# A change to a kernel

A Trainium2 kernel in raw Bass. Each change is traced through the code before it is run; then its result is given, and at the end why.

## The inputs

From the reference program:

~~~python
kernel_name = 'mk_conv_seq_d4_conv_nchw64_r4_4caf64'
~~~

The reference program's inputs, by name, type and shape:

~~~text
x: float32 [8, 16, 64, 64]
L0_conv_gn_w: float32 [16]
L0_conv_gn_b: float32 [16]
L0_conv_gate_w: float32 [16, 16]
L0_conv_gate_b: float32 [16]
L0_conv_upd_w: float32 [16, 16]
L0_conv_upd_b: float32 [16]
L1_conv_w1: float32 [96, 16]
L1_conv_g1: float32 [96]
L1_conv_b1: float32 [96]
L1_conv_m1: float32 [96]
L1_conv_v1: float32 [96]
L1_conv_wd: float32 [96, 1, 3, 3]
L1_conv_g2: float32 [96]
L1_conv_b2: float32 [96]
L1_conv_m2: float32 [96]
L1_conv_v2: float32 [96]
L1_conv_we: float32 [8, 16, 96]
L1_conv_g3: float32 [16]
L1_conv_b3: float32 [16]
L1_conv_m3: float32 [16]
L1_conv_v3: float32 [16]
L1_conv_wr: float32 [8, 16]
L1_conv_br: float32 [8]
L2_conv_w1: float32 [16, 16, 3, 3]
L2_conv_b1: float32 [16]
L2_conv_ow1: float32 [18, 16, 3, 3]
L2_conv_ob1: float32 [18]
L2_conv_g1: float32 [16]
L2_conv_be1: float32 [16]
L2_conv_w2: float32 [16, 16, 3, 3]
L2_conv_b2: float32 [16]
L2_conv_ow2: float32 [18, 16, 3, 3]
L2_conv_ob2: float32 [18]
L2_conv_g2: float32 [16]
L2_conv_be2: float32 [16]
L3_conv_centers1: float32 [16, 144]
L3_conv_gamma1: float32 [16]
L3_conv_beta1: float32 [16]
L3_conv_centers2: float32 [16, 144]
L3_conv_gamma2: float32 [16]
L3_conv_beta2: float32 [16]
~~~

## The kernel

This version passes the check below. Parts that the changes do not touch are left out, as marked.

~~~python
from contextlib import ExitStack
import numpy as np
import concourse.bass as bass
from concourse import mybir
F32 = mybir.dt.float32
I32 = mybir.dt.int32
BF16 = mybir.dt.bfloat16
ALU = mybir.AluOpType
ACT = mybir.ActivationFunctionType
AX = mybir.AxisListType
P = 128
B, C, H, W = 8, 16, 64, 64
N = H * W
CH = 512
NCH = N // CH
PIECE = N // 4
CR = CH // W
HID, NT = 96, B * 96 // P
Q = 32
NG3 = HID // Q
NGRP = B * NG3
E = 8
K = 9
PW = W + 2
PADN = PW * PW
XW = W + 4
XN = XW * XW
BLK = 16
BR = H // BLK
BPX = BR * W
QW = 16
NBK = 6
X0 = [0, 11, 22, 33, 44, 54]
WB = [11, 11, 10]
NU = len(WB)
HALO = 3
XQ = W + 2 * HALO
SLOTS = 4
NB = H // SLOTS
KR = K * SLOTS
ER = KR + 3
TW = 22
SX = W // 2
NM = NB // 2
GR = 2 * SLOTS
MROWS = GR + 2
KP = 16
ZROWS = 12
NCHUNK = NB // 2
CHUNKS = [(8 * c + 1 if c else 0, min(8 * c + 9, H)) for c in range(NCHUNK)]
CHUNK_ROWS = 9
XLIM, YLIM, XMID = 1.5, 1.0, 0.5
EPS = 1e-5
D2_EPS = 1e-12
REACH = 67
SPAN = REACH + 1
NG = 5
VEC = {}
# ... lines 59 to 65 left out
NVEC = sum(w for _, w in VEC.values())
WREP = {}
for name, width in [("gate", C), ("upd", C), ("wr", E),
                    ("cw0", K * C), ("cw1", K * C), ("dt0", K * C),
                    ("dt1", K * C), ("cn0", K * C), ("cn1", K * C), ("we", NG3 * E * C)]:
    WREP[name] = (sum(w for _, w in WREP.values()), width)
NWREP = sum(w for _, w in WREP.values())
TENSOR_HALVES = ((0, 0), (0, 1), (1, 0), (2, 0), (2, 1), (3, 0), (4, 0), (5, 0), (4, 1))
VECTOR_HALVES = ((1, 1), (3, 1), (5, 1))
BLOCKS = (((1, 0), (1, 1)), ((2, 0), (2, 1)), ((3, 0),), ((3, 1),), ((4, 0),), ((4, 1), (5, 0)), ((5, 1),), (), ())
ROUTE_STEP = 2
FIRST_TAP, SECOND_TAP = 3, 6
CONST = {}
# ... lines 79 to 82 left out
NCONST = sum(w for _, w in CONST.values())
# ... lines 84 to 86 left out
    def put(name, value):
        o, w = CONST[name]
        c[:, o:o + w] = value
# ... lines 90 to 99 left out
    first = np.array(X0)[np.searchsorted(X0, x, side="right") - 1]
    tap = p % KP
# ... lines 102 to 112 left out
def build(nc, x, const, entries, vectors, weights, offset_weights, hidden_weights, out):
    with ExitStack() as ctx:
        SIZE = 53200
        arena = ctx.enter_context(nc.sbuf_tensor("arena", [P, SIZE], F32))
        taken = [0]
        def place(width, at=None):
            if at is None:
                at = taken[0]
                taken[0] += width
            assert at + width <= SIZE, (at, width)
            return at
        def ap(at, dims, p0=0, pn=P):
            return bass.AP(arena, at + p0 * SIZE, [[SIZE, pn]] + [list(d) for d in dims])
        def cols(at, n, p0=0, pn=P):
            return ap(at, [[1, n]], p0, pn)
        CON = place(NCONST)
        VE = place(NVEC)
        WR = place(NWREP)
        def con(name, i=0, n=None):
            o, w = CONST[name]
            return cols(CON + o + i, w if n is None else n)
        def vec(name, i=0, n=1, pn=P):
            o, _ = VEC[name]
            return cols(VE + o + i, n, 0, pn)
        SMALL = place(800)
        small_at = [SMALL]
        def small(n):
            small_at[0] += n
            assert small_at[0] <= SMALL + 800
            return small_at[0] - n
        MATS = place(2 * P + NT * P + NGRP * Q + NT * K * Q)
        W_GATE, W_UPD, W_HID = MATS, MATS + P, MATS + 2 * P
        W_OUT = W_HID + NT * P
        W_WIDE = place(4 * Q)
        W_DIAG = W_OUT + NGRP * Q
        W_XS, W_WR = W_GATE, W_UPD
        W_GATE_X, W_UPD_X = W_DIAG, W_DIAG + P
        W_CONV = [MATS, W_DIAG]
        W_S64 = [W_OUT, W_DIAG + 2 * K * Q]
        assert 2 * K * Q <= (2 + NT) * P and K * 64 <= NGRP * Q and 2 * K * Q + K * 64 <= NT * K * Q
        BIG = taken[0]
        T_HID = [place(N) for _ in range(NT)]
        T_PAD = [place(PADN) for _ in range(4)]
        XIN = place(N)
        INS = ER * W
        GS = ER * TW
        RING = 3
        IN = BIG
        INK = 2 * KR * W
        IN_AT = (IN, IN + 2 * INS, IN + 2 * INS + INK)
        assert (NB - 1) % 3 == 0
        G = IN_AT[2] + INK
        YA = G + RING * 3 * GS
        XA = YA + N
        assert T_PAD[0] <= XA and XA + XN <= T_PAD[3]
        SAMP = XA + XN
        SPAR = 2 * GR * K * SX
        SR = GR * K * SX
        SE = SAMP + 2 * SPAR
        ZB = SE + 2 * 3 * SX
        ZROW = NBK * 64
        ZC = ZB + ZROWS * ZROW
        ZCB = CHUNK_ROWS * C
        ZCS = NBK * ZCB
        place(0, ZC + 2 * ZCS)
        XT = SAMP
        RAW = YA
        D1 = SAMP + SPAR
        NATS = 4 * CH
        assert 8 * CH <= SPAR and 2 * NATS <= min(N, SPAR)
        PROJ = T_PAD[3] + PADN - 2 * CH
        xt_d = nc.dram_tensor("columns", [2, XQ, 4, H, C], F32, kind="Internal").ap()
        off_d = nc.dram_tensor("offsets", [2, B * KP, H, W], F32, kind="Internal").ap()
        batch_d = nc.dram_tensor("offsets_by_batch", [B, NB, 2 * INS], F32, kind="Internal").ap()
        flag_d = nc.dram_tensor("reach", [P, 8], F32, kind="Internal").ap()
        psum = ctx.enter_context(nc.psum_tensor("psum", [P, 8, CH], F32))
        def ps(bank, off, n, pn=P):
            return psum[0:pn, bank, off:off + n]
        def ps_q(quadrant, bank):
            return psum[quadrant * Q:(quadrant + 1) * Q, bank, 0:CH]
        def ps_t(half, bank, off, n):
            return psum[half * 64:(half + 1) * 64, bank, off:off + n]
        def ap_ps(bank, dims, off=0):
            return bass.AP(psum, bank * CH + off, [[8 * CH, P]] + [list(d) for d in dims])
        def sem(name):
            return ctx.enter_context(nc.semaphore(name))
# ... lines 199 to 204 left out
        s_w0, s_hw, s_wo = sem("gate_weights_ready"), sem("hidden_weights_loaded"), sem("out_weights_ready")
        s_xr0, s_xr1 = [sem("pair_0_spread_0"), sem("pair_0_spread_1")], [sem("pair_1_spread_0"), sem("pair_1_spread_1")]
        s_xr2, s_xr3 = sem("pair_2_spread"), sem("pair_3_spread")
        s_dvd = sem("depthwise_halves_by_vector")
        s_woz = sem("out_weights_cleared")
        s_lz, s_gb, s_lb = sem("scan_resets_written"), sem("layer0_biases_ready"), sem("layer0_bias_products_ready")
        s_gate, s_upd = sem("gate_products_ready"), sem("update_products_ready")
# ... lines 212 to 220 left out
        s_clip = sem("hidden_halves_clipped")
# ... lines 222 to 224 left out
        s_proj, s_projn = sem("projection_ready"), sem("projection_normed")
# ... lines 226 to 254 left out
        def conv_bank(m):
            return 4 if m % 2 == 0 else 0
        HALF = N // 2
        HALF_ROWS = H // 2 + 2
        def dw_bank(step):
            return 0 if (len(TENSOR_HALVES) - 1 - step) % 2 == 0 else 4
        def blocks_before(step):
            return 2 + sum(len(blocks) for blocks in BLOCKS[:step])
        XR = T_HID[4]
        WIDE = [(t, pair, half) for t, half in VECTOR_HALVES for pair in range(4)
                if any(n // (2 * NG3) == pair for n in range(4 * t, 4 * t + 4))]
        assert len(WIDE) == 4
        def spread_pair(pair, half):
            return XR + (2 * pair + half) * CH
        STAT, MV, GV, NC_ = small(6 * NCH), small(4), small(4), small(4)
        ROUT, ROUTL = small(B * E), small(B * E)
        BN = small(3 * NT)
        B2Q = small(2 * NG3)
        GB, GBN, UB = small(1), small(1), small(1)
        NBV = 2 * NT + 1 + NG3
        BV = small(NBV)
        BT2 = small(NT)
        S3, B3 = small(1), small(1)
        WDS = small(NT * K)
        XS = small(1)
        FM = small(4 * 4 * 8)
        FMAX = small(8)
        OB = small(2)
        OBQ = small(4)
        COUNT = small(1)
        ENTRY = small(6)
        LAST = small(1)
        C2 = small(2)
        T0, T1, T2, T3, T4, T5 = T_HID
        FSEL, FW = IN_AT[2], IN_AT[2] + P
        FO = FW + P
        FN = FO + 2 * BPX
        FTY, FTX, FROW, FACC = (FN + (2 + i) * BPX for i in range(4))
        FSUM = G
        FCONV = FSUM + 2 * K
        assert FACC + BPX <= G and FCONV + 2 * K * P <= YA
        FALL = IN_AT[1]
        FKEY = FALL + P * 8
        FHIT = FKEY + K * BLK
        FATTR = FHIT + K * BLK
        FREACH = FATTR + 6 * K * BLK
        FNUMBER = FREACH + 2 * K * BLK
        FTAP = FNUMBER + K * BLK
        assert FNUMBER + 5 * K * BLK <= IN_AT[2]
        REGION = 2 * CR
        RP = REGION + 2
        PAIRN = RP * PW
# ... lines 307 to 312 left out
        W_DT = [place(K * P, SAMP), place(K * P, SAMP + K * P)]
        JUNK = SAMP + 2 * K * P
        def xa_rows(ch):
            return ap(XA + (ch * CR + 2) * XW + 2, [[XW, CR], [1, W]])
        def pad_rows(buf, row, col):
            return ap(buf + row * PW + col, [[PW, CR], [1, W]])
        def loaded(eng, at, low, high):
            return eng.value_load(cols(at, 1, 0, 1).bitcast(I32), min_val=low, max_val=high)
        def in_rows(n):
            return ER if n in (0, NB - 1) else KR
        def in_at(n, axis):
            return IN_AT[n % 3] + axis * in_rows(n) * W
        def in_count(L, n):
            return 64 * ((NB + 2 - n % 3) // 3 * L + n // 3 + 1)
        def arranged(L, n):
            return 32 * ((14 if n % 4 in (0, 3) else 12) * L + 3 * (n // 4 + 1) + (2 if n % 4 == 0 or n == NB - 1 else 0))
        def g_at(unit, d):
            return G + (unit % RING * 3 + d) * GS
        def z_at(row, blk):
            return ZB + (row - 1) % ZROWS * ZROW + blk * 64
        def fresh_rows(n):
            return (0 if n == 0 else SLOTS * n + 1), min(SLOTS * n + SLOTS + 1, H)
        def window_rows(n):
            first, end = fresh_rows(n)
            c = next(c for c, (a, b) in enumerate(CHUNKS) if a <= first < b)
            return c, ((0, 1), (1, end)) if n == 0 else ((first, end),)
        def spread_views(c, a, b, i):
            return (ap(z_at(a, 0) + i * C, [[64, NBK], [ZROW, b - a], [1, C]]),
                    ap(ZC + c % 2 * ZCS + (a - CHUNKS[c][0]) * C, [[ZCB, NBK], [C, b - a], [1, C]]))
        def spread_part(eng, c, a, b, i):
            return eng.tensor_scalar(*spread_views(c, a, b, i), con("image4", i, 1), None, ALU.mult)
        def row_parts(bank, s, rho, y, rows):
            return ((ap(YA + y * W + WB[0] * s, [[W, rows], [TW, 2], [1, WB[0]]]),
                     ap_ps(bank, [[SX, rows], [WB[0], 2], [1, WB[0]]], rho * SX)),
                    (ap(YA + y * W + 2 * TW + WB[2] * s, [[W, rows], [1, WB[2]]]),
                     ap_ps(bank, [[SX, rows], [1, WB[2]]], rho * SX + 2 * WB[0])))
        UNITS = NB * NU
        @block.sync
        def _(sp):
# ... lines 352 to 360 left out
            for first in (0, W + HALO):
                for r in range(2):
                    sp.dma_start(bass.AP(xt_d.tensor, (r * XQ + first) * 4 * H * C, [[H * C, 4 * HALO], [1, H * C]]),
                                 cols(T_PAD[3], H * C, 0, 4 * HALO)).then_inc(s_zp, 16)
            for pair in (0, 2):
                for ch in range(NCH):
                    sp.wait_ge(s_xsum, ch + 1)
                    sp.dma_start(cols(spread_pair(pair, ch // 4), CH, Q * (ch % 4), Q),
                                 cols(XIN + ch * CH, CH, Q * pair, Q)
                                 ).then_inc(s_xr0[ch // 4] if pair == 0 else s_xr2, 16)
            def store_offsets(L, m):
                sp.wait_ge(s_d1, 4 * L + m + 1)
                for axis in range(2):
                    for h in range(2):
                        sp.dma_start(bass.AP(off_d.tensor, axis * B * KP * N + (2 * m + h) * CH,
                                             [[N, 2 * KP], [2 * KP * N, 4], [1, CH]]),
                                     ap(D1 + m % 2 * NATS, [[CH, 4], [1, CH]], 64 * axis + Q * h, Q)
                                     ).then_inc(s_ds[m], 16)
            def arrange_batch(L, n):
                sp.wait_ge(s_ds[min(SLOTS * n + SLOTS, H - 1) // BLK], 64 * (L + 1))
                if n >= 4:
                    sp.wait_ge(s_u, NB * L + n - 3)
                elif L == 1:
                    sp.wait_ge(s_u, NB)
                def taps(ky, at, step, row, rows):
                    for axis in range(2):
                        sp.dma_start(bass.AP(batch_d.tensor, (2 * n * ER + axis * in_rows(n)) * W + at,
                                             [[2 * NB * INS, B], [step, 3], [1, rows * W]]),
                                     bass.AP(off_d.tensor, (axis * B * KP + 3 * (ky + 1)) * N + row * W,
                                             [[KP * N, B], [N, 3], [1, rows * W]])).then_inc(s_ar[n % 4], 16)
# ... lines 391 to 404 left out
            sp.dma_start(cols(W_CONV[0], 2 * K * Q), offset_weights[0, :, 0:2 * K * Q]).then_inc(s_wc, 16)
            sp.wait_ge(s_proj, NCH)
            sp.dma_start(cols(W_S64[0], K * 64), offset_weights[0, :, 2 * K * Q:]).then_inc(s_ws, 16)
            for L in range(2):
# ... lines 409 to 436 left out
        def _(dve):
            v = nc.vector
            count = [0]
            def link(ins):
                count[0] += 1
                ins.then_inc(s_v, 1)
                dve.wait_ge(s_v, count[0])
            def chunk_stats(src, ch):
                return v.bn_stats(cols(STAT + 6 * ch, 6), cols(src + ch * CH, CH))
            def channel_stats(shift=None):
                link(v.bn_aggr(cols(MV, 2), cols(STAT, 6 * NCH)))
                if shift is not None:
                    link(v.tensor_tensor(cols(MV, 1), cols(MV, 1), shift, ALU.add))
                v.scalar_tensor_tensor(cols(MV + 1, 1), cols(MV, 1), cols(MV, 1), cols(MV + 1, 1), ALU.mult,
                                       ALU.add).then_inc(s_stat, 1)
            def norm_coefficients(n, count_, gamma, beta, shift=None):
# ... lines 453 to 462 left out
                link(v.tensor_tensor(cols(NC_ + 3, 1), cols(GV, 1), cols(NC_, 1), ALU.mult))
                v.tensor_tensor(cols(NC_ + 1, 1), beta, cols(NC_ + 3, 1), ALU.subtract).then_inc(s_coef, 1)
            for ch in range(NCH):
                if ch % 2 == 0:
# ... lines 467 to 477 left out
            def by_image(at, name, width):
                o, _ = CONST["same_image"]
                return v.tensor_tensor(ap(at, [[width, B], [1, width]]),
                                       ap(WR + WREP[name][0], [[0, B], [1, width]]),
                                       ap(CON + o, [[C, B], [0, width]]), ALU.mult)
# ... lines 483 to 503 left out
            link(v.tensor_tensor(cols(BN + NT, NT), vec("b1", 0, NT), cols(BN + NT, NT), ALU.subtract))
            link(v.tensor_tensor(cols(B2Q, NG3), vec("b2q", 0, NG3), cols(B2Q, NG3), ALU.subtract))
            link(v.tensor_tensor(cols(B3, 1), vec("b3"), cols(B3, 1), ALU.subtract))
            link(v.tensor_tensor(cols(BT2, NT), vec("m2", 0, NT), cols(BN + 2 * NT, NT), ALU.mult))
            link(v.tensor_tensor(cols(BT2, NT), vec("b2", 0, NT), cols(BT2, NT), ALU.subtract))
            v.tensor_tensor(ap(WDS, [[K, NT], [1, K]]), ap(VE + VEC["wd"][0], [[K, NT], [1, K]]),
                            ap(BN + 2 * NT, [[1, NT], [0, K]]), ALU.mult).then_inc(s_bnc, 1)
            dve.wait_ge(s_gb, 1)
            dve.wait_ge(s_lz, 1)
# ... lines 513 to 538 left out
            for t in range(NT):
                v.tensor_tensor(ap(W_DIAG + t * K * Q, [[Q, K], [1, Q]]),
                                ap(CON + CONST["ident_q"][0], [[0, K], [1, Q]]),
                                ap(WDS + t * K, [[1, K], [0, Q]]), ALU.mult).then_inc(s_diag, 1)
            def clip_hidden(t, half):
                first, end = (0, HALF_ROWS) if half == 0 else (HALF_ROWS, PW)
                dve.wait_ge(s_relu, NCH * t + (5 if half == 0 else NCH))
                part = cols(T_PAD[t % 4] + first * PW, (end - first) * PW)
                v.tensor_scalar(part, part, 6.0, None, ALU.min).then_inc(s_clip, 1)
            def clip_depthwise(step):
                t, half = TENSOR_HALVES[step]
                dve.wait_ge(s_dwa, 4 * step + 4)
                part = cols(T_HID[t] + half * HALF, HALF)
                v.tensor_scalar(part, part, 6.0, None, ALU.min).then_inc(s_hid, 1)
            def depthwise(t, half, first, end):
                if first == 0:
                    dve.wait_ge(s_clip, 2 * t + 2)
                acc = ap(T_HID[t] + half * HALF, [[W, H // 2], [1, W]])
                for k in range(first, end):
                    tap = ap(T_PAD[t % 4] + (half * H // 2 + k // 3) * PW + k % 3, [[PW, H // 2], [1, W]])
                    weight = cols(WDS + t * K + k, 1)
                    if k == 0:
                        link(v.tensor_scalar(acc, tap, weight, cols(BT2 + t, 1), ALU.mult, ALU.add))
                    else:
                        link(v.scalar_tensor_tensor(acc, tap, weight, acc, ALU.mult, ALU.add))
                if end == K:
                    v.tensor_scalar(acc, acc, 0.0, 6.0, ALU.max, ALU.min).then_inc(s_dvd, 1)
            def pool_channels():
                dve.wait_ge(s_xsum, NCH)
                link(v.tensor_reduce(cols(XS, 1), cols(XIN, N), AX.X, ALU.add))
                v.tensor_tensor(ap(W_WR, [[E, B], [1, E]]), ap(WR + WREP["wr"][0], [[0, B], [1, E]]),
                                ap(CON + CONST["same_image"][0], [[C, B], [0, E]]), ALU.mult)
                v.tensor_copy(cols(W_XS, P), ap(XS, [[0, P]])).then_inc(s_pool_w, 1)
            def bias_route():
                dve.wait_ge(s_route, 1)
                v.scalar_tensor_tensor(ap(ROUTL, [[E, B], [1, E]]),
                                       ap_ps(dw_bank(ROUTE_STEP + 1), [[E, B], [1, E]]), 1.0 / N,
                                       ap(VE + VEC["br"][0], [[0, B], [1, E]]), ALU.mult, ALU.add).then_inc(s_rl, 1)
            def mix_experts():
                dve.wait_ge(s_rsig, 1)
                mixed = T_HID[5]
                for g_ in range(NG3):
                    ins = v.tensor_tensor(ap(mixed + g_ * B * E * C, [[E * C, B], [C, E], [1, C]]),
                                          ap(WR + WREP["we"][0] + g_ * E * C, [[0, B], [C, E], [1, C]]),
                                          ap(ROUT, [[E, B], [1, E], [0, C]]), ALU.mult)
                link(ins)
                dve.wait_ge(s_woz, 1)
                for g_ in range(NG3):
                    for odd in range(2):
                        ins = v.tensor_reduce(ap(W_OUT + (NG3 * odd + g_) * Q + odd * C, [[2 * NG3 * Q, B // 2], [1, C]]),
                                              ap(mixed + (g_ * B + odd) * E * C, [[2 * E * C, B // 2], [1, C], [C, E]]),
                                              AX.X, ALU.add)
                link(ins)
                for part, n in [(part, n) for part, (t, pair, _) in enumerate(WIDE) for n in range(4 * t, 4 * t + 4)
                                if n // (2 * NG3) == pair]:
                    ins = v.tensor_copy(cols(W_WIDE + part * Q, Q, Q * (n % 4), Q), cols(W_OUT + n * Q, Q, Q * (n % 4), Q))
                ins.then_inc(s_wo, 1)
            clip_hidden(0, 0)
            clip_hidden(0, 1)
            pool_channels()
            clip_hidden(1, 0)
            clip_hidden(1, 1)
            depthwise(1, 1, 0, 2)
            clip_depthwise(0)
            depthwise(1, 1, 2, 4)
            clip_hidden(2, 0)
            depthwise(1, 1, 4, 6)
            clip_hidden(2, 1)
            bias_route()
            depthwise(1, 1, 6, 8)
            clip_depthwise(1)
            depthwise(1, 1, 8, K)
            clip_hidden(3, 0)
            mix_experts()
            clip_depthwise(2)
            clip_hidden(3, 1)
            depthwise(3, 1, 0, 2)
            clip_depthwise(3)
            depthwise(3, 1, 2, 4)
            clip_hidden(4, 0)
            depthwise(3, 1, 4, 6)
            clip_depthwise(4)
            depthwise(3, 1, 6, 8)
            clip_hidden(4, 1)
            depthwise(3, 1, 8, K)
            clip_hidden(5, 0)
            clip_depthwise(5)
            clip_hidden(5, 1)
            depthwise(5, 1, 0, 3)
            clip_depthwise(6)
            depthwise(5, 1, 3, 7)
            clip_depthwise(7)
            depthwise(5, 1, 7, K)
            clip_depthwise(8)
            dve.wait_ge(s_dw, 4 * len(TENSOR_HALVES))
            v.memset(cols(XA, 2 * XW + 2), 0.0)
            v.memset(ap(XA + 3 * XW - 2, [[XW, H], [1, 4]]), 0.0)
# ... lines 636 to 640 left out
            def copy_columns(L, g_):
                dve.wait_ge(s_tp, 8 * L + g_ + 1)
                v.tensor_copy(ap(XT + 4 * g_ * C, [[C, 4], [H // 2 * C, B], [1, C]]),
                              ap_ps(g_, [[P, 4], [C, B], [1, C]])).then_inc(s_xtv, 1)
            def bound_offsets(L, m):
                dve.wait_ge(s_cve, 16 * L + 4 * m + 4)
                if m >= 2:
                    dve.wait_ge(s_ds[m - 2], 64 * (L + 1))
                raw, d1 = RAW + m % 2 * NATS, D1 + m % 2 * NATS
                link(v.tensor_scalar(cols(d1, NATS), cols(raw, NATS), con("minus_limit"), con("limit"), ALU.max,
                                     ALU.min))
                v.tensor_tensor(ap(d1, [[W, 4 * 8], [1, W]], 0, 64), ap(d1, [[W, 4 * 8], [1, W]], 0, 64),
                                ap(CON + CONST["ramp"][0], [[0, 4 * 8], [1, W]], 0, 64), ALU.add).then_inc(s_d1, 1)
            def reach(L, m):
                ins = v.tensor_reduce(cols(FM + m * 32, 32), ap(RAW + m % 2 * NATS, [[W, 32], [1, W]]), AX.X, ALU.max,
                                      apply_absolute_value=True)
                ins.then_inc(s_red, 1)
                if m == 3:
                    dve.wait_ge(s_red, 4 * (L + 1))
                    v.tensor_reduce(cols(FMAX, 8), ap(FM, [[1, 8], [8, 16]]), AX.X, ALU.max).then_inc(s_am, 1)
            def batch(L, n):
                rows = in_rows(n)
# ... lines 663 to 665 left out
                for u in range(NU):
# ... lines 667 to 671 left out
                    v.scalar_tensor_tensor(term(1), term(1), 1.0, part(tx), ALU.subtract, ALU.mult)
                    v.scalar_tensor_tensor(term(2), part(ty), 0.0, part(tx), ALU.min, ALU.mult).then_inc(s_g, 1)
                    if u == 1 and 1 <= n < NB - 1:
                        spread_windows(L, n + 1)
            def spread_windows(L, n):
                c, parts = window_rows(n)
                dve.wait_ge(s_zc[c % 2], 64 * (NCHUNK // 2 * L + c // 2 + 1))
                dve.wait_ge(s_un, UNITS * L + NU * max(n - 1, 0))
                for a, b in parts:
                    for i in range(2):
                        ins = spread_part(v, c, a, b, i)
                ins.then_inc(s_zv, 1)
            def add_shared_rows(L, j):
                dve.wait_ge(s_yc, NM * L + j + 1)
                for s in range(2):
                    for own, new in row_parts(4 + 2 * (j % 2) + s, s, 0, GR * j - 1, 2):
                        ins = v.tensor_tensor(own, own, new, ALU.add)
                ins.then_inc(s_yd, 1)
            def far_link(ins, last=False):
                ins.then_inc(s_fc, 1)
                if last:
                    dve.wait_ge(s_fc, dve.snap(far_chain) + 1)
                dve.reg_add(far_chain, far_chain, 1)
                if not last:
                    dve.wait_ge(s_fc, dve.snap(far_chain))
# ... lines 697 to 700 left out
            def far_block(L):
# ... lines 702 to 744 left out
                def tent_before_relu(dst, off, i):
                    far_link(v.tensor_scalar(cols(dst, BPX), cols(off, BPX), -1.0, step_at(i + 1), ALU.mult, ALU.add))
                    far_link(v.scalar_tensor_tensor(cols(dst, BPX), cols(off, BPX), step_at(i - 1), cols(dst, BPX),
                                                    ALU.subtract, ALU.min))
                far_link(v.memset(cols(FACC, BPX), 0.0), last=True)
                def row_of_neighbours(at_, j, first, end, sign):
                    tent_before_relu(FTY, at_, j)
                    far_link(v.tensor_scalar(cols(FTY, BPX), cols(FTY, BPX), 0.0, None, ALU.max))
# ... lines 753 to 796 left out
            def far_samples(L, many):
                with dve.If(many > 0):
                    with dve.Fori(0, many):
                        far_block(L)
            def distance_weights(L):
                o = WR + WREP[f"dt{L}"][0]
                link(v.tensor_scalar(cols(o, K * C), cols(o, K * C), -2.0, None, ALU.mult))
                v.tensor_tensor(ap(W_DT[L], [[P, K], [C, B], [1, C]]), ap(o, [[C, K], [0, B], [1, C]]),
                                ap(CON + CONST["same_image"][0], [[0, K], [C, B], [0, C]]),
                                ALU.mult).then_inc(s_dw3, 1)
                link(v.tensor_tensor_reduce(cols(JUNK, K * C), cols(WR + WREP[f"cn{L}"][0], K * C),
                                            cols(WR + WREP[f"cn{L}"][0], K * C), 1.0, 0.0, ALU.mult, ALU.add,
                                            cols(C2 + L, 1)))
# ... lines 810 to 846 left out
            def distance(L):
# ... lines 848 to 856 left out
                for c in range(2):
                    for i in range(4):
                        dve.wait_ge(s_dp, NCH * L + 4 * c + i + 1)
                        v.tensor_scalar(cols(D3 + (2 * i + c) * CH, CH), ps(4 * c + i, 0, CH), cols(C2 + L, 1), D2_EPS,
                                        ALU.add, ALU.max).then_inc(s_d2, 1)
                    for i in range(4):
                        dve.wait_ge(s_dist, NCH * L + 4 * c + i + 1)
# ... lines 864 to 869 left out
            def copy_lower_borders():
                dve.wait_ge(s_hp, 2)
                for j in range(3):
                    ins = v.tensor_copy(ap(XP3 + (RP - 1) * PW + 1, [[PAIRN, 4], [1, W]], Q * j, Q),
                                        psum[Q * j:Q * (j + 1), 4 + j + 1, 4 * W:8 * W].rearrange(
                                            "p (i w) -> p i w", w=W))
                ins.then_inc(s_hv, 1)
# ... lines 877 to 887 left out
        def _(act):
            a = nc.scalar
            def deviation(n):
                act.wait_ge(s_var, n + 1)
                a.activation(cols(GV + 3, 1), cols(GV + 2, 1), ACT.Sqrt).then_inc(s_std, 1)
# ... lines 893 to 912 left out
            def hidden(t, half, bank):
                if t == 3:
                    act.wait_ge(s_zp, 64)
                if t >= 4:
                    act.wait_ge(s_dw, 4 + 4 * max(step for step, part in enumerate(TENSOR_HALVES) if part[0] == t - 4))
                    act.wait_ge(s_dvd, sum(part[0] <= t - 4 for part in VECTOR_HALVES))
                for i in range(4):
                    ch = 4 * half + i
                    act.wait_ge(s_c1, NCH * t + ch + 1)
                    a.activation(pad_rows(T_PAD[t % 4], ch * CR + 1, 1), ap_ps(bank + i, [[W, CR], [1, W]]),
                                 ACT.Relu, bias=cols(BN + NT + t, 1), scale=cols(BN + t, 1)).then_inc(s_relu, 1)
            def depthwise_relu(step):
                t, half = TENSOR_HALVES[step]
                for i in range(4):
                    act.wait_ge(s_dw, 4 * step + i + 1)
                    if t == NT - 1:
                        act.wait_ge(s_wo, 1)
                    a.activation(cols(T_HID[t] + half * HALF + i * CH, CH), ps(dw_bank(step) + i, 0, CH), ACT.Relu,
                                 bias=cols(B2Q + (4 * t + i) % NG3, 1)).then_inc(s_dwa, 1)
            hidden(0, 0, dw_bank(0))
            hidden(0, 1, dw_bank(1))
# ... lines 934 to 940 left out
            for ch in range(NCH):
                act.wait_ge(s_proj, ch + 1)
                if ch >= 2:
                    act.wait_ge(s_xa, ch - 1)
                a.activation(cols(PROJ + (ch % 2) * CH, CH), ps((ch + 4) % 8, 0, CH), ACT.Identity, bias=cols(B3, 1),
                             scale=cols(S3, 1)).then_inc(s_projn, 1)
            def copy_columns(L, g_):
                act.wait_ge(s_tp, 8 * L + g_ + 1)
                a.activation(ap(XT + 4 * g_ * C, [[C, 4], [H // 2 * C, B], [1, C]]),
                             ap_ps(g_, [[P, 4], [C, B], [1, C]]), ACT.Copy).then_inc(s_xta, 1)
            def copy_offsets(L, m):
                if m >= 2:
                    act.wait_ge(s_red, 4 * L + m - 1)
                    act.wait_ge(s_d1, 4 * L + m - 1)
                for i in range(4):
                    act.wait_ge(s_cv, 16 * L + 4 * m + i + 1)
                    a.activation(cols(RAW + m % 2 * NATS + i * CH, CH), ps(conv_bank(m) + i, 0, CH), ACT.Identity,
                                 bias=cols(OB + L, 1)).then_inc(s_cve, 1)
            def spread_windows(L, n):
                c, parts = window_rows(n)
                act.wait_ge(s_zc[c % 2], 64 * (NCHUNK // 2 * L + c // 2 + 1))
                act.wait_ge(s_un, UNITS * L + NU * max(n - 1, 0))
                for a, b in parts:
                    for i in (2, 3):
                        ins = nc.scalar.activation(*spread_views(c, a, b, i), ACT.Copy, scale=con("image4", i, 1))
                ins.then_inc(s_za, 1)
            def distances(L, n):
                act.wait_ge(s_in[n % 3], in_count(L, n))
                tx = cols(in_at(n, 0), in_rows(n) * W)
                a.activation(tx, tx, ACT.Abs, bias=con("minus_q")).then_inc(s_u, 1)
            def y_terms(L, unit):
                n, u = divmod(unit, NU)
                if unit >= RING:
                    act.wait_ge(s_un, UNITS * L + unit - RING + 1)
                part = ap(in_at(n, 1) + u * TW, [[W, in_rows(n)], [1, 2 * WB[u]]])
                term = lambda d: ap(g_at(unit, d), [[TW, in_rows(n)], [1, 2 * WB[u]]])
                a.activation(term(0), part, ACT.Copy, scale=-1.0)
                a.activation(term(1), part, ACT.Abs).then_inc(s_nd, 1)
            def copy_samples(L, unit):
                n, u = divmod(unit, NU)
# ... lines 981 to 992 left out
            def copy_rows(L, j):
                rho = 1 if j == 0 else 2
                y = GR * j - 1 + rho
                act.wait_ge(s_ct, NM * L + j + 1)
                for s in range(2):
                    for own, new in row_parts(4 + 2 * (j % 2) + s, s, rho, y, min(GR * j + GR + 1, H) - y):
                        ins = a.activation(own, new, ACT.Copy)
                ins.then_inc(s_yc, 1)
# ... lines 1001 to 1071 left out
        def _(pe):
            t_ = nc.tensor
            def group_sums(n, mask):
                pe.wait_ge(s_stat, n + 1)
                t_.matmul(ps(0, 0, 2), con(mask), cols(MV, 2), start=True, stop=True).then_inc(s_grp, 1)
            pe.wait_ge(s_const, 16)
            group_sums(0, "same_pair")
            pe.wait_ge(s_w0, 2)
            pe.wait_ge(s_coef, 1)
            t_.matmul(ps(7, 0, 1), cols(W_GATE, P), cols(NC_ + 1, 1), start=True, stop=True)
            t_.matmul(ps(7, 1, 1), cols(W_UPD, P), cols(NC_ + 1, 1), start=True, stop=True).then_inc(s_lb, 1)
            pe.wait_ge(s_w0, 4)
            for ch in range(NCH):
                if ch >= 4:
                    pe.wait_ge(s_g_act, ch - 3)
                t_.matmul(ps(ch % 4, 0, CH), cols(W_GATE_X, P), cols(XIN + ch * CH, CH), start=True,
                          stop=True).then_inc(s_gate, 1)
                if ch == 3:
                    pe.wait_ge(s_gb, 1)
                if ch >= 4:
                    pe.wait_ge(s_blend, ch - 3)
                t_.matmul(ps(4 + ch % 4, 0, CH), cols(W_UPD_X, P), cols(XIN + ch * CH, CH), start=True,
                          stop=True).then_inc(s_upd, 1)
            pe.wait_ge(s_blend, NCH)
            pe.wait_ge(s_hw, 16)
            pe.wait_ge(s_g_act, NCH)
            def first_hidden():
                for ch in range(NCH):
                    pe.wait_ge(s_xsum, ch + 1)
                    t_.matmul(ps(dw_bank(ch // 4) + ch % 4, 0, CH), cols(W_HID, P), cols(XIN + ch * CH, CH), start=True,
                              stop=True).then_inc(s_c1, 1)
            def hidden(t, half, bank):
                pe.wait_ge(s_relu, 4 * (2 * t + half))
# ... lines 1105 to 1116 left out
            def route(bank):
                pe.wait_ge(s_pool_w, 1)
                t_.matmul(ps(bank, 0, B * E), cols(W_XS, P), cols(W_WR, B * E), start=True, stop=True).then_inc(s_route, 1)
            def depthwise(step):
                t, half = TENSOR_HALVES[step]
                if step >= 2:
                    pe.wait_ge(s_dwa, 4 * (step - 1))
                if step >= 1:
                    pe.wait_ge(s_relu, 4 * blocks_before(step))
                pe.wait_ge(s_clip, 2 * t + half + 1)
                pending = list(BLOCKS[step])
                for k in range(K):
                    if k == FIRST_TAP:
                        if step >= 1:
                            pe.wait_ge(s_dwa, 4 * step)
                        if step == ROUTE_STEP:
                            route(dw_bank(step + 1))
                    if k == SECOND_TAP and step == ROUTE_STEP:
                        pe.wait_ge(s_rl, 1)
                    if pending and k == (SECOND_TAP if step == ROUTE_STEP or len(pending) < len(BLOCKS[step]) else FIRST_TAP):
                        hidden(*pending.pop(0), dw_bank(step + 1))
                    for i in range(4):
                        for j in range(4):
                            row = (4 * half + j) * CR + k // 3
                            ins = t_.matmul(ps_q(j, dw_bank(step) + i), cols(W_DIAG + (t * K + k) * Q, Q, Q * i, Q),
                                            ap(T_PAD[t % 4] + row * PW + k % 3, [[PW, CR], [1, W]], Q * i, Q),
                                            start=(k == 0), stop=(k == K - 1))
                            if k == K - 1 and j == 3:
                                ins.then_inc(s_dw, 1)
            def project(half):
                mine = [[n for n in range(2 * NG3 * pair, 2 * NG3 * (pair + 1)) if (n // 4, half) not in VECTOR_HALVES]
                        for pair in range(4)]
                wide = [(part, t, pair) for part, (t, pair, half_) in enumerate(WIDE) if half_ == half]
                for m in range(2 * NG3):
                    for j in range(4):
                        for pair in range(4):
                            n = 2 * NG3 * pair + m
                            if n not in mine[pair]:
                                continue
                            t, i = divmod(n, 4)
                            ins = t_.matmul(ps_q(pair, 4 * (1 - half) + j), cols(W_OUT + n * Q, Q, Q * j, Q),
                                            cols(T_HID[t] + half * HALF + i * CH, CH, Q * j, Q), start=(n == mine[pair][0]),
                                            stop=(not wide and m == 2 * NG3 - 1))
                        if m == 2 * NG3 - 1 and not wide:
                            ins.then_inc(s_proj, 1)
                if wide:
                    pe.wait_ge(s_dvd, len(VECTOR_HALVES))
                    for j in range(4):
                        for part, t, pair in wide:
                            ins = t_.matmul(ps_q(pair, 4 * (1 - half) + j), cols(W_WIDE + part * Q, Q),
                                            cols(T_HID[t] + half * HALF + j * CH, CH), start=False, stop=True)
                        ins.then_inc(s_proj, 1)
            first_hidden()
            pe.wait_ge(s_diag, NT)
            for step in range(len(TENSOR_HALVES)):
                depthwise(step)
            pe.wait_ge(s_wo, 1)
            for half in range(2):
                pe.wait_ge(s_hid, 1 + max(step for step, part in enumerate(TENSOR_HALVES) if part[1] == half))
                project(half)
            far_done = pe.alloc_register("far_done_by_tensor")
            pe.reg_mov(far_done, 0)
            for L in range(2):
                def convolve(m):
                    pe.wait_ge(s_xa, NCH * L + max(min(2 * m + 3, NCH), 4))
                    for t in range(K):
                        for i in range(4):
# ... lines 1184 to 1192 left out
                def turn_columns(g_):
                    for r in range(4 * g_, 4 * g_ + 4):
                        for half in range(2):
                            ins = t_.matmul(ps_t(half, g_, r % 4 * P, P), cols(XA + (half * H // 2 + r + 2) * XW + 2, W),
                                            con("ident"), start=True, stop=True)
                    ins.then_inc(s_tp, 1)
                def sample(unit):
# ... lines 1200 to 1224 left out
                    ins.then_inc(s_un, 1)
                def contract(j, first=0, end=K):
                    if first == 0:
                        pe.wait_ge(s_se, UNITS * L + 2 * NU * (j + 1))
# ... lines 1229 to 1271 left out
                def far_block():
# ... lines 1273 to 1285 left out
                    pe.wait_ge(s_rs, pe.snap(far_done))
                    t_.matmul(ps(1, 0, BPX), cols(FW, P), cols(FACC, BPX), start=True, stop=True).then_inc(s_rp, 1)
                pe.wait_ge(s_any, L + 1)
                many = loaded(pe, COUNT, 0, K * BLK)
# ... lines 1290 to 1293 left out
            def move_borders():
                pe.wait_ge(s_x3, 4)
                for row, step, at in ((REGION, 1, 0), (1, -1, 4 * W)):
                    for j in range(4):
                        if 0 <= j + step < 4:
                            ins = t_.matmul(psum[Q * (j + step):Q * (j + step + 1), 4 + j, at:at + 4 * W],
                                            cols(CON + CONST["ident"][0] + Q * j, Q, Q * j, Q),
                                            ap(XP3 + row * PW + 1, [[PAIRN, 4], [1, W]], Q * j, Q),
                                            start=True, stop=True)
                    ins.then_inc(s_hp, 1)
            def distances(L):
                def image(row, i, j):
                    if L == 0:
                        return ap(XA + (REGION * j + row + 1) * XW + 1, [[XW, CR], [1, W]], Q * i, Q)
                    return ap(XP3 + j * PAIRN + row * PW, [[PW, CR], [1, W]], Q * i, Q)
                def sums(row, i, j):
                    return cols(HS3 + ((REGION * j if L == 0 else RP * j) + row) * W, CH, Q * i, Q)
# ... lines 1311 to 1340 left out
        def _(pool):
# ... lines 1342 to 1347 left out
                g.memset(ap(buf + (whole + 1) * PW - 1, [[PW, H - whole], [1, 2]]), 0.0)
                ins = g.memset(cols(buf + (PW - 1) * PW - 1, PW + 1), 0.0)
            ins.then_inc(s_padz, 1)
            g.memset(cols(W_WIDE, 4 * Q), 0.0)
            g.memset(cols(W_OUT, NGRP * Q), 0.0).then_inc(s_woz, 1)
            def store_columns(L, part):
                first, end = ((0, 20), (20, 32))[part]
                groups = (3, 2) if part == 0 else (4, 4)
                pool.wait_ge(s_xta, 4 * L + groups[0])
                pool.wait_ge(s_xtv, 4 * L + groups[1])
                for half in range(2):
                    for r in range(2):
                        g.dma_start(bass.AP(xt_d.tensor, ((r * XQ + HALO) * 4 * H + half * H // 2 + first) * C,
                                             [[4 * H * C, W], [H * C, 4], [1, (end - first) * C]]),
                                     ap(XT + r * 4 * H // 2 * C + first * C, [[H // 2 * C, 4], [1, (end - first) * C]],
                                        64 * half, 64)).then_inc(s_xs[part], 16)
            def load_windows(L, c):
                pool.wait_ge(s_xs[0], 64 * (L + 1))
# ... lines 1366 to 1376 left out
            def load_batch(L, n):
                pool.wait_ge(s_ar[n % 4], arranged(L, n))
                if n >= 3:
                    pool.wait_ge(s_g, UNITS * L + NU * (n - 2))
                for half in range(2):
                    for r in range(2):
                        g.dma_start(cols(in_at(n, 0), 2 * in_rows(n) * W, 64 * r + 32 * half, 32),
                                    bass.AP(batch_d.tensor, 2 * (4 * r * NB + n) * INS,
                                            [[0, QW // 2], [2 * NB * INS, 4], [1, 2 * in_rows(n) * W]])
                                    ).then_inc(s_in[n % 3], 16)
            for pair in (1, 3):
                for ch in range(NCH):
                    pool.wait_ge(s_xsum, ch + 1)
                    g.dma_start(cols(spread_pair(pair, ch // 4), CH, Q * (ch % 4), Q),
                                cols(XIN + ch * CH, CH, Q * pair, Q)
                                ).then_inc(s_xr1[ch // 4] if pair == 1 else s_xr3, 16)
            pool.wait_ge(s_zp, 64)
            for L in range(2):
# ... lines 1395 to 1406 left out
            g.memset(ap(XP3, [[PW, 4 * RP], [PW - 1, 2]]), 0.0)
            g.memset(ap(XP3 + 1, [[PAIRN, 4], [(RP - 1) * PW, 2], [1, W]]), 0.0).then_inc(s_cz, 1)
def layout(i):
    f = lambda a: np.ascontiguousarray(np.asarray(a), dtype=np.float32)
# ... lines 1411 to 1413 left out
    def vec(name, value):
        o, w = VEC[name]
        vectors[:, o:o + w] = value.reshape(P, w)
    def wrep(name, value):
        o, w = WREP[name]
        weights[:, o:o + w] = value.reshape(P, w)
    per_channel = lambda a: np.tile(f(a), B)
# ... lines 1421 to 1427 left out
    by_tile = lambda a: np.tile(f(a), (B,) + (1,) * (f(a).ndim - 1)).reshape(NT, P, -1).transpose(1, 0, 2)
# ... lines 1429 to 1431 left out
    for name in ("g2", "b2", "m2", "v2"):
        vec(name + "q", np.tile(f(i["L1_conv_" + name]).reshape(NG3, Q).T, (P // Q, 1)))
    vec("br", np.tile(f(i["L1_conv_br"]), (P, 1)))
# ... lines 1435 to 1439 left out
    per_image = lambda a: np.tile(f(a), (B, 1))
# ... lines 1441 to 1443 left out
    wrep("we", np.tile(f(i["L1_conv_we"]).transpose(2, 0, 1).reshape(NG3, Q, E * C).transpose(1, 0, 2).reshape(Q, -1),
# ... lines 1445 to 1461 left out
    for t in range(NT):
        for j in range(4):
            image, group = divmod(4 * t + j, NG3)
            rows = np.arange(P) // C == image if t == 0 else np.arange(P) // C % 2 == image % 2
            hidden_weights[rows, t, j] = np.tile(w1[Q * group:Q * (group + 1)].T, (rows.sum() // C, 1))
    return vectors, weights, offset_weights, hidden_weights.reshape(P, NT * P)
def kernel(**inputs):
# ... lines 1469 to 1475 left out
    args = [nc.dram_tensor(k, a.shape, F32, kind="ExternalInput").ap() for k, a in arrays.items()]
    args.append(nc.dram_tensor("out_0", (B, C, H, W), F32, kind="ExternalOutput").ap())
# ... lines 1478 to 1481 left out
~~~

## The check

Each version is built for the chip and then run in the instruction-level simulator with its race detector on. The run must end, and the outputs must be finite and agree with the reference within bounds. A version can fail by a data race, a semaphore race, a deadlock, NaN or inf, wrong values, a read of memory that it has not written, or a refusal by the build. The simulator fills memory that was never written with NaN and refuses most reads of bytes that still belong to an earlier tile.

## Change 1, to the kernel above

~~~diff
--- before.py
+++ after.py
@@ -70,9 +70,8 @@
                     ("dt1", K * C), ("cn0", K * C), ("cn1", K * C), ("we", NG3 * E * C)]:
     WREP[name] = (sum(w for _, w in WREP.values()), width)
 NWREP = sum(w for _, w in WREP.values())
-TENSOR_HALVES = ((0, 0), (0, 1), (1, 0), (2, 0), (2, 1), (3, 0), (4, 0), (5, 0), (4, 1))
-VECTOR_HALVES = ((1, 1), (3, 1), (5, 1))
-BLOCKS = (((1, 0), (1, 1)), ((2, 0), (2, 1)), ((3, 0),), ((3, 1),), ((4, 0),), ((4, 1), (5, 0)), ((5, 1),), (), ())
+TENSOR_HALVES = tuple((t, half) for t in range(NT) for half in range(2))
+BLOCKS = tuple(((t + 1, half),) if t + 1 < NT else () for t, half in TENSOR_HALVES)
 ROUTE_STEP = 2
 FIRST_TAP, SECOND_TAP = 3, 6
 CONST = {}
@@ -143,7 +142,6 @@
         MATS = place(2 * P + NT * P + NGRP * Q + NT * K * Q)
         W_GATE, W_UPD, W_HID = MATS, MATS + P, MATS + 2 * P
         W_OUT = W_HID + NT * P
-        W_WIDE = place(4 * Q)
         W_DIAG = W_OUT + NGRP * Q
         W_XS, W_WR = W_GATE, W_UPD
         W_GATE_X, W_UPD_X = W_DIAG, W_DIAG + P
@@ -205,7 +203,6 @@
         s_w0, s_hw, s_wo = sem("gate_weights_ready"), sem("hidden_weights_loaded"), sem("out_weights_ready")
         s_xr0, s_xr1 = [sem("pair_0_spread_0"), sem("pair_0_spread_1")], [sem("pair_1_spread_0"), sem("pair_1_spread_1")]
         s_xr2, s_xr3 = sem("pair_2_spread"), sem("pair_3_spread")
-        s_dvd = sem("depthwise_halves_by_vector")
         s_woz = sem("out_weights_cleared")
         s_lz, s_gb, s_lb = sem("scan_resets_written"), sem("layer0_biases_ready"), sem("layer0_bias_products_ready")
         s_gate, s_upd = sem("gate_products_ready"), sem("update_products_ready")
@@ -261,9 +258,6 @@
         def blocks_before(step):
             return 2 + sum(len(blocks) for blocks in BLOCKS[:step])
         XR = T_HID[4]
-        WIDE = [(t, pair, half) for t, half in VECTOR_HALVES for pair in range(4)
-                if any(n // (2 * NG3) == pair for n in range(4 * t, 4 * t + 4))]
-        assert len(WIDE) == 4
         def spread_pair(pair, half):
             return XR + (2 * pair + half) * CH
         STAT, MV, GV, NC_ = small(6 * NCH), small(4), small(4), small(4)
@@ -273,7 +267,6 @@
         GB, GBN, UB = small(1), small(1), small(1)
         NBV = 2 * NT + 1 + NG3
         BV = small(NBV)
-        BT2 = small(NT)
         S3, B3 = small(1), small(1)
         WDS = small(NT * K)
         XS = small(1)
@@ -504,8 +497,6 @@
             link(v.tensor_tensor(cols(BN + NT, NT), vec("b1", 0, NT), cols(BN + NT, NT), ALU.subtract))
             link(v.tensor_tensor(cols(B2Q, NG3), vec("b2q", 0, NG3), cols(B2Q, NG3), ALU.subtract))
             link(v.tensor_tensor(cols(B3, 1), vec("b3"), cols(B3, 1), ALU.subtract))
-            link(v.tensor_tensor(cols(BT2, NT), vec("m2", 0, NT), cols(BN + 2 * NT, NT), ALU.mult))
-            link(v.tensor_tensor(cols(BT2, NT), vec("b2", 0, NT), cols(BT2, NT), ALU.subtract))
             v.tensor_tensor(ap(WDS, [[K, NT], [1, K]]), ap(VE + VEC["wd"][0], [[K, NT], [1, K]]),
                             ap(BN + 2 * NT, [[1, NT], [0, K]]), ALU.mult).then_inc(s_bnc, 1)
             dve.wait_ge(s_gb, 1)
@@ -550,19 +541,6 @@
                 dve.wait_ge(s_dwa, 4 * step + 4)
                 part = cols(T_HID[t] + half * HALF, HALF)
                 v.tensor_scalar(part, part, 6.0, None, ALU.min).then_inc(s_hid, 1)
-            def depthwise(t, half, first, end):
-                if first == 0:
-                    dve.wait_ge(s_clip, 2 * t + 2)
-                acc = ap(T_HID[t] + half * HALF, [[W, H // 2], [1, W]])
-                for k in range(first, end):
-                    tap = ap(T_PAD[t % 4] + (half * H // 2 + k // 3) * PW + k % 3, [[PW, H // 2], [1, W]])
-                    weight = cols(WDS + t * K + k, 1)
-                    if k == 0:
-                        link(v.tensor_scalar(acc, tap, weight, cols(BT2 + t, 1), ALU.mult, ALU.add))
-                    else:
-                        link(v.scalar_tensor_tensor(acc, tap, weight, acc, ALU.mult, ALU.add))
-                if end == K:
-                    v.tensor_scalar(acc, acc, 0.0, 6.0, ALU.max, ALU.min).then_inc(s_dvd, 1)
             def pool_channels():
                 dve.wait_ge(s_xsum, NCH)
                 link(v.tensor_reduce(cols(XS, 1), cols(XIN, N), AX.X, ALU.add))
@@ -588,48 +566,20 @@
                         ins = v.tensor_reduce(ap(W_OUT + (NG3 * odd + g_) * Q + odd * C, [[2 * NG3 * Q, B // 2], [1, C]]),
                                               ap(mixed + (g_ * B + odd) * E * C, [[2 * E * C, B // 2], [1, C], [C, E]]),
                                               AX.X, ALU.add)
-                link(ins)
-                for part, n in [(part, n) for part, (t, pair, _) in enumerate(WIDE) for n in range(4 * t, 4 * t + 4)
-                                if n // (2 * NG3) == pair]:
-                    ins = v.tensor_copy(cols(W_WIDE + part * Q, Q, Q * (n % 4), Q), cols(W_OUT + n * Q, Q, Q * (n % 4), Q))
                 ins.then_inc(s_wo, 1)
             clip_hidden(0, 0)
             clip_hidden(0, 1)
             pool_channels()
-            clip_hidden(1, 0)
-            clip_hidden(1, 1)
-            depthwise(1, 1, 0, 2)
-            clip_depthwise(0)
-            depthwise(1, 1, 2, 4)
-            clip_hidden(2, 0)
-            depthwise(1, 1, 4, 6)
-            clip_hidden(2, 1)
-            bias_route()
-            depthwise(1, 1, 6, 8)
-            clip_depthwise(1)
-            depthwise(1, 1, 8, K)
-            clip_hidden(3, 0)
-            mix_experts()
-            clip_depthwise(2)
-            clip_hidden(3, 1)
-            depthwise(3, 1, 0, 2)
-            clip_depthwise(3)
-            depthwise(3, 1, 2, 4)
-            clip_hidden(4, 0)
-            depthwise(3, 1, 4, 6)
-            clip_depthwise(4)
-            depthwise(3, 1, 6, 8)
-            clip_hidden(4, 1)
-            depthwise(3, 1, 8, K)
-            clip_hidden(5, 0)
-            clip_depthwise(5)
-            clip_hidden(5, 1)
-            depthwise(5, 1, 0, 3)
-            clip_depthwise(6)
-            depthwise(5, 1, 3, 7)
-            clip_depthwise(7)
-            depthwise(5, 1, 7, K)
-            clip_depthwise(8)
+            for step in range(len(TENSOR_HALVES)):
+                if step == ROUTE_STEP:
+                    bias_route()
+                for t, half in BLOCKS[step]:
+                    clip_hidden(t, half)
+                if step > 0:
+                    clip_depthwise(step - 1)
+                if step == ROUTE_STEP + 1:
+                    mix_experts()
+            clip_depthwise(len(TENSOR_HALVES) - 1)
             dve.wait_ge(s_dw, 4 * len(TENSOR_HALVES))
             v.memset(cols(XA, 2 * XW + 2), 0.0)
             v.memset(ap(XA + 3 * XW - 2, [[XW, H], [1, 4]]), 0.0)
@@ -915,7 +865,6 @@
                     act.wait_ge(s_zp, 64)
                 if t >= 4:
                     act.wait_ge(s_dw, 4 + 4 * max(step for step, part in enumerate(TENSOR_HALVES) if part[0] == t - 4))
-                    act.wait_ge(s_dvd, sum(part[0] <= t - 4 for part in VECTOR_HALVES))
                 for i in range(4):
                     ch = 4 * half + i
                     act.wait_ge(s_c1, NCH * t + ch + 1)
@@ -1144,28 +1093,16 @@
                             if k == K - 1 and j == 3:
                                 ins.then_inc(s_dw, 1)
             def project(half):
-                mine = [[n for n in range(2 * NG3 * pair, 2 * NG3 * (pair + 1)) if (n // 4, half) not in VECTOR_HALVES]
-                        for pair in range(4)]
-                wide = [(part, t, pair) for part, (t, pair, half_) in enumerate(WIDE) if half_ == half]
                 for m in range(2 * NG3):
                     for j in range(4):
                         for pair in range(4):
                             n = 2 * NG3 * pair + m
-                            if n not in mine[pair]:
-                                continue
                             t, i = divmod(n, 4)
                             ins = t_.matmul(ps_q(pair, 4 * (1 - half) + j), cols(W_OUT + n * Q, Q, Q * j, Q),
-                                            cols(T_HID[t] + half * HALF + i * CH, CH, Q * j, Q), start=(n == mine[pair][0]),
-                                            stop=(not wide and m == 2 * NG3 - 1))
-                        if m == 2 * NG3 - 1 and not wide:
-                            ins.then_inc(s_proj, 1)
-                if wide:
-                    pe.wait_ge(s_dvd, len(VECTOR_HALVES))
-                    for j in range(4):
-                        for part, t, pair in wide:
-                            ins = t_.matmul(ps_q(pair, 4 * (1 - half) + j), cols(W_WIDE + part * Q, Q),
-                                            cols(T_HID[t] + half * HALF + j * CH, CH), start=False, stop=True)
-                        ins.then_inc(s_proj, 1)
+                                            cols(T_HID[t] + half * HALF + i * CH, CH, Q * j, Q), start=(m == 0),
+                                            stop=(m == 2 * NG3 - 1))
+                            if m == 2 * NG3 - 1 and pair == 3:
+                                ins.then_inc(s_proj, 1)
             first_hidden()
             pe.wait_ge(s_diag, NT)
             for step in range(len(TENSOR_HALVES)):
@@ -1348,7 +1285,6 @@
                 g.memset(ap(buf + (whole + 1) * PW - 1, [[PW, H - whole], [1, 2]]), 0.0)
                 ins = g.memset(cols(buf + (PW - 1) * PW - 1, PW + 1), 0.0)
             ins.then_inc(s_padz, 1)
-            g.memset(cols(W_WIDE, 4 * Q), 0.0)
             g.memset(cols(W_OUT, NGRP * Q), 0.0).then_inc(s_woz, 1)
             def store_columns(L, part):
                 first, end = ((0, 20), (20, 32))[part]
~~~

### Trace

1. Hunks in diff order.
   - `TENSOR_HALVES` becomes 12 entries in (t, half) order. `BLOCKS[s]` holds one block for s = 0..9 and none for 10 and 11. `VECTOR_HALVES` goes.
   - `W_WIDE`, `s_dvd`, `WIDE` with its assert, and `BT2` with its two links go.
   - DVE `depthwise` goes. `mix_experts` drops a link and the copies into `W_WIDE`, so `s_wo` rides on the last `tensor_reduce`.
   - The DVE call list becomes a loop over 12 steps.
   - ACT `hidden` loses its `s_dvd` wait.
   - PE `project` loses `mine` and `wide`, with `start=(m == 0)` and `s_proj` on pair 3.
   - The Pool memset of `W_WIDE` goes.

2. Placement. `W_WIDE` came from `place(4 * Q)` after all of MATS, while `W_DIAG = W_OUT + NGRP * Q` lies inside MATS. BIG moves down 128 words and everything above moves with it; the relative asserts keep their value. No printed line still names `W_WIDE`, `BT2`, `WIDE` or `s_dvd`. Space only shrinks.

3. Banks. `dw_bank(step)` now uses 11 - step: step 0 is bank 4, step 1 bank 0, step 10 bank 4, step 11 bank 0. `first_hidden` fills banks 4..7 then 0..3, and ACT uses `hidden(0, 0, dw_bank(0))`, the same mapping. Can step 0 overwrite banks 4..7 before ACT drains them? PE waits `s_clip` 1, and `clip_hidden(0, 0)` waits `s_relu` 5, which is past the four relus of banks 4..7. Block (1,0) goes to bank 0 after `pe.wait_ge(s_relu, 4 * (2 * t + half))` = 8, when banks 0..3 are drained.

4. Middle and last trips. Step 5 (t=2, half=1, bank 0) waits `s_dwa` 16, so step 3, the previous user of bank 0, is drained. It also waits `s_relu` 4*(2+5)=28, so block (3,0), which step 4 put in bank 0, is drained. At k=3 it waits `s_dwa` 20, so step 4 has left bank 4 before block (3,1) enters it. Step 11 waits `s_relu` 4*12=48, and twelve blocks of four relus give exactly 48. No bank overlap is left.

5. Could the new DVE order deadlock? `clip_hidden(1, 0)` waits 8+5=13 relus and so needs the first chunk of block (1,1), which PE issues in step 1 at k=3.
   - PE step 1 needs `s_relu` 12, `s_clip` 2 and `s_dwa` 4. None depends on that clip.
   - PE step 2 needs `s_clip` 3, met once relu 13 arrives.
   - In general `clip_hidden(t, 0)` needs PE step 2t-1, which of the clips needs only `s_clip` 2t, and the two clips of t-1 supply it earlier in DVE order.
   - The last such case is t=5: relu 45 comes from step 9, which needs `s_clip` 10, already given by (4,1).

   No cycle appears among the printed waits.

6. Route. PE step 2 at k=3 waits `s_dwa` 8 and routes into bank 0; at k=6 it waits `s_rl`. DVE calls `bias_route()` before `clip_hidden(2, 0)`, after only (1,0), (1,1) and `clip_depthwise(0)`, all fed by step 1. Putting `clip_hidden(2, 0)` first would have needed relu 21 and closed a loop; the loop body puts it second. `bias_route` reads `dw_bank(3)` = 0, the bank written. Block (2,0) enters bank 0 only after `s_rl`. ACT's step loop and the sigmoid behind `s_rsig` are left out, so their order cannot be checked.

7. `mix_experts` at DVE step 3. Its input is linked and `s_woz` is waited, and the six reduces write W_OUT on all 128 partitions. The Trainium skill describes VectorE's queue as strict FIFO, and a semaphore attached to an engine instruction fires on its completion. The last reduce therefore stands for the earlier ones. The dropped link only protected copies that reread W_OUT. PE reads W_OUT after `s_wo`.

8. Could ACT now write T_HID[5] over `mixed`? `mixed` takes 3*8*8*16=3072 words and reaches into half 1. Both steps 10 and 11 have t == NT-1 and wait `s_wo`. Closed for the newly tensor-computed half too.

9. Is the spread input in XR = T_HID[4] still needed when (4,0) and (4,1) are written at steps 8 and 9? Half 0 holds pairs 0 and 1, half 1 pairs 2 and 3. Block t=5 has n=20..23, which is pair 3. Step 8 overwrites pairs 0 and 1, last needed by t=2. Step 9 overwrites pair 3 half 1, read by block (5,1), which PE issues at k=3 of step 9. `depthwise_relu(9)` waits `s_dw` 37 and up, incremented at k=8. The skill says matmuls start and complete in program order, so (5,1)'s reads are finished. The DMA waits inside PE `hidden` are left out.

10. T_PAD reuse without `s_dvd`. ACT block (4,*) waits `s_dw` 4+4*1=8, so both t=0 halves are read. Block (5,*) waits 4+4*3=16, so steps 2 and 3 are finished with T_PAD[1]. The only reader behind `s_dvd` was the removed DVE routine. T_PAD[3] keeps its `s_zp` wait. The XA memset waits `s_dw` 48, exactly 12*4.

11. Rows: step (t,0) reads pad rows up to 24+2+7=33. `clip_hidden(t, 0)` covers 0..33, and row 33 comes from chunk 4, hence relu 5. Step (t,1) starts at row 32, covered by both clips, and `s_clip` 2t+2 is waited.

12. Projection. `s_hid` rises in order 1..12. Half 0's greatest step is 10, so PE waits 11 and writes banks 4..7; step 10 used those and is drained. Step 11 may still drain from banks 0..3. Half 1 waits 12 and writes banks 0..3. Each quadrant `pair` in bank j gets six matmuls, started at m=0 and stopped at m=5. The skill puts the clear of accumulate bits per bank and quadrant, so the four pairs' starts do not disturb each other. Row tile j always targets bank base+j, so different row tiles do not share a bank. `s_proj` gains 4 per half, total 8 = NCH, as ACT and SP expect.

13. Layout of the halves formerly on DVE: ACT now stores quadrant j of `T_HID[t] + half * HALF + i * CH` as spatial chunk j of group n=4t+i. `project` reads exactly that with `W_OUT + n * Q` at partitions Q*j. Bias is `B2Q` at (4t+i)%3, matching the group order. Every half of all six tiles is written and clipped before its read, so no old layout or unwritten word is consumed.

14. Weighing: the riskiest new access is the step 9 overwrite of XR pair 3, closed by `act.wait_ge(s_dw, 4 * step + i + 1)` behind block (5,1) in PE order. The tightest wait chain, `bias_route` before `clip_hidden(2, 0)`, also closes. No fault is found in the printed lines; the remaining doubt is the omitted ACT loop and SP waits. A pass is expected.

Verdict before the run: it passes the check (chance of passing: 92 in 100).

### Result

The version passed the check. It also gave the right result on a Trainium2 chip.

## Why change 1 passed

A near version deadlocked:

~~~text
DeadlockException: Deadlock detected!
simulate(): machine quiescent with 25 timeline(s) still parked — deadlock:
  core 0 I-11855: parked on SemWait { wait: SyncWait { sync_type: semaphore, id: 156, ant_name: Some("columns_copied_by_scalar"), wait_mode: sem_ge_imm, wait_value: Some(3), wait_reg: None }, receive_overhead_ns: 8 }
  core 0 I-2828: parked on SemWait { wait: SyncWait { sync_type: semaphore, id: 136, ant_name: Some("routing_biased"), wait_mode: sem_ge_imm, wait_value: Some(1), wait_reg: None }, receive_overhead_ns: 8 }
[cut]
~~~

From that version to this one:

~~~diff
--- before.py
+++ after.py
@@ -572,10 +572,10 @@
             pool_channels()
             for step in range(len(TENSOR_HALVES)):
+                if step == ROUTE_STEP:
+                    bias_route()
                 for t, half in BLOCKS[step]:
                     clip_hidden(t, half)
                 if step > 0:
                     clip_depthwise(step - 1)
-                if step == ROUTE_STEP:
-                    bias_route()
                 if step == ROUTE_STEP + 1:
                     mix_experts()
~~~

The easiest place to break is the routing handshake. In PE step 2 (`ROUTE_STEP`), `route(dw_bank(step + 1))` runs at k=3, and at k=6 `pe.wait_ge(s_rl, 1)` stands before `hidden(2, 0)`. Only `bias_route()` on DVE raises `s_rl`. In this version the DVE loop calls it first in step 2, after clips whose inputs come from `first_hidden` and PE steps 0 and 1, so it is reached.

The near version called it after `clip_hidden(2, 0)`. That clip waits for `s_relu` 8*2+5=21. With one block per step, only 16 relus exist by then: block (2,0) sits behind the `s_rl` wait, and relu 21 needs (2,1), which PE issues in step 3. DVE waits for PE and PE for DVE. The message shows I-2828 parked on `routing_biased` ≥ 1, likely `s_rl`, since the line naming the semaphore is left out. `columns_copied_by_scalar` ≥ 3 is likely Pool's `store_columns`, stalled downstream.

The original kernel also ran both t=2 clips before `bias_route()`. Its `BLOCKS[1]` held (2,0) and (2,1), so the last of the 24 relus they need came from blocks issued in PE step 1. The rule, that a queue must not wait on work its own later increment releases, comes from the code. The simulator and the chip run both passed.

The trace in hindsight. The forecast was right. Step 6 decided it: it named relu 21 and the loop that the near version then showed. One phrase there is false: the clips before `bias_route()` are "all fed by step 1". `clip_depthwise(0)` waits for `s_dwa` 4, the output of PE step 0, and `clip_hidden(1, 0)` also needs block (1,0), issued in step 0. The conclusion stands, as both steps precede PE step 2. Steps 6, 9 and 14 left doubts on omitted lines: ACT's step loop with the sigmoid behind `s_rsig`, the waits inside PE `hidden`, and SP waits. The pass shows no hang or race there in the simulated run, and the chip gave the right result.

To carry over. When a change spreads a producer's blocks over later steps, recount, for each handshake in the middle of a step, which blocks exist by then, and check that the answering engine waits on none beyond them before its reply.
